# A change to a kernel

A Trainium2 kernel in raw Bass. Each change is traced through the code before it is run; then its result is given, and at the end why.

## The inputs

From the reference program:

~~~python
kernel_name = 'mk_gnn_ffn_d1_gnn_r8_648e0a'
~~~

The reference program's inputs, by name, type and shape:

~~~text
x: float32 [6250, 256]
src: int32 [106250]
dst: int32 [106250]
L0_gnn_Wq: float32 [256, 25]
L0_gnn_bq: float32 [25]
L0_gnn_Wk: float32 [256, 25]
L0_gnn_bk: float32 [25]
L0_ffn_gamma: float32 [256]
L0_ffn_beta: float32 [256]
L0_ffn_Wr: float32 [256, 8]
L0_ffn_br: float32 [8]
L0_ffn_W1: float32 [8, 256, 512]
L0_ffn_b1: float32 [8, 512]
L0_ffn_W2: float32 [8, 512, 256]
L0_ffn_b2: float32 [8, 256]
~~~

## The kernel

This version passes the check below. Parts that the changes do not touch are left out, as marked.

~~~python
import concourse.bass as bass
from concourse import mybir
from contextlib import ExitStack
F32 = mybir.dt.float32
BF16 = mybir.dt.bfloat16
F16 = mybir.dt.float16
I32 = mybir.dt.int32
I16 = mybir.dt.int16
U32 = mybir.dt.uint32
ALU = mybir.AluOpType
ACT = mybir.ActivationFunctionType
X_AXIS = mybir.AxisListType.X
XY_AXIS = mybir.AxisListType.XY
AT_LEAST = "sem-ge"
P = 128
N = 6250
D = 256
S = 25
# ... lines 19 to 44 left out
ROW = D + 1 + S
# ... lines 46 to 51 left out
PIECES = [(c * CH, (c + 1) * CH) for c in range(NCH - 1)] + [(NT - CH, NT - CH + SPLIT), (NT - CH + SPLIT, NT)]
NP = len(PIECES)
EARLY_STEPS = 9
ITEMS_AFTER = 4
ICOLS = 81
ITEMS = P * ICOLS
TBITS = 128
NULL = NULL_H + TBITS * (NG - 1)
BIG = 1e30
DK = 5.0
CAP = 6528
ST = 256
MROW = D + 4
ECOLS = CAP // P
LCOLS = NE * ECOLS
EARLY = 4
FCOLS = 176 + 2 * EARLY
XN_BASE = 0
XN_ROW0 = ST
XN_ROWS = XN_ROW0 + NT * P
FIRST_PART = 4
MAXBLK = 2 * N // ST + NE + EARLY
CHBLK = 2 * CH
PAIRS = 2 * CH
OUT_ROWS = N + ST
def build(nc, x, src, dst, Wq, bq, Wk, bk, gamma, beta, Wr, br, W1, b1, W2, b2, out):
    ctx = ExitStack()
    with ctx:
        def sb(name, shape, dt=F32):
            return ctx.enter_context(nc.sbuf_tensor(name, shape, dt))
        def sem(name):
            return ctx.enter_context(nc.semaphore(name))
        ctx.enter_context(nc.allow_non_contiguous_dma(reason="small columns of weights"))
        rows_dram = nc.dram_tensor("rows_dram", (NT * P, ROW), F32, kind="Internal").ap()
        item_dram = nc.dram_tensor("item_dram", (2 * ITEMS,), I16, kind="Internal").ap()
        dst_dram = nc.dram_tensor("dst_dram", (NG * GE,), I16, kind="Internal").ap()
        xn_dram = nc.dram_tensor("xn_dram", (XN_ROWS, MROW), F32, kind="Internal").ap()
        acc = sb("acc", [P, NTX, ROW])
        nm_all = sb("nm_all", [P, NTX])
        item_row = sb("item_row", [1, 2 * ITEMS], I16)
        srccol = sb("srccol", [P, NG, G], I32)
        ident = sb("ident", [P, P])
        tri = sb("tri", [P, P], BF16)
        ones = sb("ones", [P, P])
        ones_b = sb("ones_b", [P, P], BF16)
        iota8 = sb("iota8", [P, NE])
        ecap = sb("ecap", [P, NE])
# ... lines 99 to 105 stand in the diff
        wrg = sb("wrg", [P, 2, NE])
        lbias = sb("lbias", [P, NE])
        gcol = sb("gcol", [P, 2])
        bcol = sb("bcol", [P, 2])
        epsc = sb("epsc", [P, 3])
        arena_b = sb("arena_b", [P, 9816])
        kT = arena_b[:, 0:NTX * P]
        k4 = arena_b[:, NTX * P:NTX * P + 2 * CH * P].rearrange("p (b u j s) -> p b u j s", b=2, u=CH, j=G)
        krow = arena_b[:, 8200:8200 + NT * S].rearrange("p (t s) -> p t s", t=NT)
        dstb = arena_b[:, 6400:7424].bitcast(I16).rearrange("p (n e) -> p n e", n=XSLOTS)
        sc = arena_b[:, 7424:8448].rearrange("p (b n) -> p b n", b=2)
        probT = arena_b[:, 8448:8448 + G * 3 * HP].rearrange("p (j n) -> p j n", j=G)
        probT_ends = arena_b[:, 8448:8448 + G * 3 * HP].rearrange("p (j x n) -> p j x n", j=G, x=3)[:, :, 0:3:2, :]
        win_node = sb("win_node", [P, 2 * NTX])
        w1s = arena_b[:, 0:2048].rearrange("p (e c h) -> p e c h", e=2, c=2)
        w2s = arena_b[:, 2048:4096].rearrange("p (e c d) -> p e c d", e=2, c=4)
        b2b = arena_b[:, 4096:6144].rearrange("p (e d) -> p e d", e=NE)
        b1c = arena_b[:, 9722:9722 + 4 * NE]
        filled = arena_b[:, 9754:9754 + 2 * EARLY]
        known = arena_b[:, 9762:9762 + 2 * EARLY]
        offset = arena_b[:, 9770:9770 + 2 * EARLY]
        none_e = arena_b[:, 9778:9778 + 2 * EARLY]
        cnt_e = arena_b[:, 9786:9787]
# ... lines 129 to 136 stand in the diff
        dst16 = arena_a[:, 4500:4500 + 512].bitcast(I16)
        xlT = arena_a[:, 5100:5100 + 512].rearrange("p (b c n) -> p b c n", b=2, c=2)
        diag = arena_a[:, 5700:5700 + 4 * GP].bitcast(BF16).rearrange("p (k q) -> p k q", k=8)
        win2 = arena_a[:, 6600:6600 + 4 * NTX].rearrange("p (k h) -> p k h", k=2)
        xg = arena_a[:, 0:XSLOTS * 2 * G * ROW].rearrange("p (n r) -> p n r", r=ROW)
        xrows = arena_a[:, 4528:4528 + 2 * MROW].rearrange("p (k r) -> p k r", k=2)
        xT = arena_a[:, 5056:5568].rearrange("p (c n) -> p c n", c=2)
        hT = arena_a[:, 5568:6592].rearrange("p (m n) -> p m n", m=4)
        ybuf = arena_a[:, 6592:7104].rearrange("p (k d) -> p k d", k=2)
        ysum = arena_a[:, 7104:7616].rearrange("p (k d) -> p k d", k=2)
        cntb = arena_a[:, 9100:9100 + 4 * NG].rearrange("p (k g) -> p k g", k=4)
        incl = arena_a[:, 10000:10000 + 2 * NG].rearrange("p (k g) -> p k g", k=2)
        basef = arena_a[:, 10420:10420 + 2 * NG].rearrange("p (k g) -> p k g", k=2)
        first = arena_a[:, 10840:10840 + 2 * NG].rearrange("p (k g) -> p k g", k=2)
        stepw = arena_a[:, 11260:11260 + 2 * NG].rearrange("p (k g) -> p k g", k=2)
        gsel = arena_a[:, 11680:11680 + NG]
        g128 = arena_a[:, 11900:11900 + NG]
        zerog = arena_a[:, 12110:12110 + NG]
        tail = arena_a[:, 7000:7000 + 2 * MROW].rearrange("p (k r) -> p k r", k=2)
        reach = arena_a[:, 8000:8000 + 2 * NG].rearrange("p (k g) -> p k g", k=2)
        itemidx = arena_a[:, 8500:8500 + ICOLS]
        xr = arena_a[:, 9100:9100 + CH * D].rearrange("p (u d) -> p u d", u=CH)
        rows = arena_a[:, 10892:10892 + CH * MROW].rearrange("p (u r) -> p u r", u=CH)
        betas = arena_a[:, 12400:12400 + 2 * P].rearrange("p (h n) -> p h n", h=2)
        xnT = sb("xnT", [P, 2, 2, P])
        lbase = xnT[:, :, :, :].rearrange("p b c n -> p (b c n)")[:, 0:LCOLS]
        chthr = sb("chthr", [P, 1])
        chend = sb("chend", [P, 1])
        chi = sb("chi", [P, 1], I32)
        kc = sb("kc", [P, BLK])
        segf = sb("segf", [1, NCH])
        segl = sb("segl", [1, NCH], I32)
        segh = sb("segh", [1, NCH], I32)
        relcol = arena_b[:, 9704:9704 + CH + 1]
        cbase = arena_b[:, 9714:9714 + NCH]
        iota16 = arena_b[:, 9500:9500 + LCOLS // 2].bitcast(I16)
        ab = sb("ab", [P, 4, P], F16)
        bb = sb("bb", [P, 4, LCOLS], F16)
        ltok = sb("ltok", [P, LCOLS])
        lflatf = arena_a[:, 0:FCOLS]
        lnone = arena_a[:, FCOLS:2 * FCOLS]
        lflat = arena_a[:, 2 * FCOLS:3 * FCOLS].bitcast(I32)
        st = sb("st", [P, 2, CH, 6])
        mv = sb("mv", [P, 2, CH, 2])
        lnv = sb("lnv", [P, 2, CH])
        rstd = sb("rstd", [P, 2, CH])
        ghl = sb("ghl", [P, 2, 2], I32)
        ghb = sb("ghb", [P, 2, 2], I32)
        span = sb("span", [P, 2, 2], I32)
        vals = sb("vals", [P, 4, 2])
        icode = arena_a[:, 7530:7530 + 2 * ICOLS].rearrange("p (x c) -> p x c", x=2)
        ivalid = arena_a[:, 7692:7692 + 2 * ICOLS].rearrange("p (x c) -> p x c", x=2)
        ilist = arena_a[0:ICOLS, 7856:7856 + P].bitcast(I16).rearrange("c (x p) -> c x p", x=2)
# ... lines 190 to 196 stand in the diff
        nmo = sb("nmo", [P, 2])
        nbias = sb("nbias", [P, 2])
        alpha = sb("alpha", [P, 2])
        rl = sb("rl", [P, CH])
        lg = sb("lg", [P, CH, NE])
        top = sb("top", [P, CH, NE])
        topi = sb("topi", [P, CH, NE], U32)
        idxf = sb("idxf", [P, CH, 2])
        oh = sb("oh", [P, 2, CH, NE])
        asg = sb("asg", [P, CH + 1, NE], BF16)
        tdiff = sb("tdiff", [P, CH])
        ex = sb("ex", [P, CH])
        den2 = sb("den2", [P, CH])
        w0 = sb("w0", [P, CH])
        ebase = sb("ebase", [P, NE])
        slotv = sb("slotv", [P, CH, NE])
        slotp = sb("slotp", [P, 2, CH, NE])
        slotf = sb("slotf", [P, 2, CH])
        slots = sb("slots", [P, 2, CH], I32)
        scol = sb("scol", [P, 2, CH])
        spart = sb("spart", [P, 2, CH])
        cnt_i = sb("cnt_i", [1, NE], I32)
        nst_i = sb("nst_i", [1, NE], I32)
        nst_f = sb("nst_f", [1, NE])
        zero8 = sb("zero8", [1, NE])
        eend_f = sb("eend_f", [1, NE])
# ... lines 223 to 232 stand in the diff
        score_bank = pb[4]
        score_pairs = score_bank[:, :].rearrange("p (h o n) -> p o h n", h=2, o=2)
        sums_bank = [pb[3], pb[1]]
        hidden_bank = [pb[1], pb[2], pb[5], pb[6]]
        early_bank = [pb[5], pb[6], pb[5], pb[6]]
        s_cst = sem("s_cst"); s_zero = sem("s_zero"); s_wl = sem("s_wl"); s_wq = sem("s_wq")
        s_x = [sem(f"s_x{i}") for i in range(NCH)]; s_edge = sem("s_edge")
        s_id = sem("s_id"); s_win = sem("s_win"); s_d16 = sem("s_d16"); s_d16w = sem("s_d16w"); s_grpd = sem("s_grpd"); s_gs = sem("s_gs")
        s_ci = sem("s_ci"); s_rawf = sem("s_rawf"); s_et = sem("s_et"); s_ec = sem("s_ec")
        s_eng0 = sem("s_eng0")
        s_v0 = sem("s_v0"); s_grp = sem("s_grp"); s_grpb = sem("s_grpb"); s_iw = sem("s_iw"); s_ir = sem("s_ir")
        s_st = sem("s_st"); s_mv = sem("s_mv"); s_ln = sem("s_ln"); s_rs = sem("s_rs"); s_xl = sem("s_xl"); s_xp = sem("s_xp")
        s_tp = sem("s_tp"); s_kr = sem("s_kr"); s_kb = sem("s_kb"); s_k4 = sem("s_k4"); s_e2 = sem("s_e2"); s_ln2 = sem("s_ln2"); s_r2 = sem("s_r2"); s_ev = sem("s_ev"); s_qk = sem("s_qk"); s_kt = sem("s_kt")
        s_z = sem("s_z"); s_qks = sem("s_qks"); s_q = sem("s_q"); s_m0 = sem("s_m0"); s_rw = sem("s_rw"); s_code = sem("s_code")
        s_it = sem("s_it")
        s_idx = [sem(f"s_idx{i}") for i in range(XSLOTS)]
        s_db = [sem(f"s_db{i}") for i in range(XSLOTS)]
        s_g = [sem(f"s_g{i}") for i in range(XSLOTS)]
        s_qs = sem("s_qs"); s_qt = sem("s_qt"); s_qTs = sem("s_qTs"); s_kts = sem("s_kts"); s_mask = sem("s_mask")
        s_pz = sem("s_pz"); s_sc = sem("s_sc"); s_om = sem("s_om"); s_nb = sem("s_nb")
        s_ms = sem("s_ms"); s_p = sem("s_p"); s_al = sem("s_al"); s_pt = sem("s_pt"); s_pts = sem("s_pts")
        s_pv = sem("s_pv"); s_acc = sem("s_acc")
        tk_v = sem("tk_v"); tk_a = sem("tk_a"); tk_p = sem("tk_p"); tk_g = sem("tk_g"); tk_s = sem("tk_s")
        a_x = sem("a_x"); a_o = sem("a_o"); a_rw = sem("a_rw"); a_meta = sem("a_meta"); a_lgd = sem("a_lgd")
        a_ab = sem("a_ab"); a_lm = sem("a_lm"); a_ls = sem("a_ls"); a_lv = sem("a_lv")
        s_ch = sem("s_ch"); s_kc = sem("s_kc"); s_seg = sem("s_seg"); s_sg = sem("s_sg"); s_tk = sem("s_tk")
        a_v = sem("a_v"); a_wr = sem("a_wr"); a_lb = sem("a_lb"); a_x2 = sem("a_x2"); a_rl = sem("a_rl")
        a_st = sem("a_st"); a_mv = sem("a_mv"); a_ln = sem("a_ln"); a_rs = sem("a_rs")
        a_xn = sem("a_xn"); a_tp = sem("a_tp"); a_ev = sem("a_ev"); a_lg = sem("a_lg"); a_df = sem("a_df")
        a_ex = sem("a_ex"); a_as = sem("a_as"); a_pos = sem("a_pos"); a_slot = sem("a_slot")
        a_cnt = sem("a_cnt"); a_tail = sem("a_tail"); e_b1 = sem("e_b1"); e_b2 = sem("e_b2"); e_c = sem("e_c"); e_l = sem("e_l"); e_i = sem("e_i")
        b_w = [sem(f"b_w{i}") for i in range(2)]
        b_c = sem("b_c"); b_lf = sem("b_lf"); b_ln = sem("b_ln"); b_lz = sem("b_lz"); b_lx = sem("b_lx"); b_v = sem("b_v"); b_rl = sem("b_rl"); b_eq = sem("b_eq"); b_ws = sem("b_ws")
        b_tl = sem("b_tl"); b_tok = sem("b_tok"); b_b1 = sem("b_b1"); b_xt = sem("b_xt"); b_xe = sem("b_xe")
        b_h = sem("b_h"); b_g = sem("b_g"); b_y = sem("b_y"); b_meta = sem("b_meta")
        b_ys = sem("b_ys"); b_yb = sem("b_yb"); b_sc = [sem(f"b_sc{i}") for i in range(2)]
        block = ctx.enter_context(nc.Block())
        def col(ap, i, n=1):
            return ap[:, bass.ds(i, n)]
        item_words = item_row[:, :].bitcast(I32)
        def kept(eng, value, low, high):
            return eng.snap(eng.to_reg(value), donate=True, min_val=low, max_val=high)
        def item_reader(eng, k):
            words, known = {}, {}
            def word(x, a):
                w = x * (ITEMS // 2) + a // 2
                if w not in words:
# ... lines 280 to 285 left out
            def tiles(x, a):
# ... lines 287 to 292 left out
            return window, tiles, group
# ... lines 294 to 303 left out
        def counter(eng, k):
            known = {}
            def number(a, times=1):
                if (a, times) not in known:
                    known[a, times] = times * (4 * k + a) if isinstance(k, int) else eng.to_reg(k * (4 * times) + a * times)
                return known[a, times]
            return number
# ... lines 311 to 322 left out
        def made(i):
# ... lines 324 to 326 left out
            return bank[:, 0:(t1 - t0) * 2 * S].rearrange("p (u s) -> p u s", s=2 * S)
# ... lines 328 to 331 left out
        def _(sp):
# ... lines 333 to 372 left out
            def quad(k):
                number = counter(sp, k)
                _, _, group = item_reader(sp, k)
                for s in range(XSLOTS):
# ... lines 377 to 379 left out
                    sp.wait_ge(s_mask, number(s + 1))
# ... lines 381 to 426 left out
        def _(g):
            def cst(ins):
                ins.then_inc(s_cst, 1)
# ... lines 430 to 503 left out
            with g.Fori(0, n_quads) as k:
                number = counter(g, k)
                for j in range(XSLOTS):
                    s = (PEEL + j) % XSLOTS
                    g.wait_ge(s_idx[s], g.to_reg(k * 32 + (32 if j < XSLOTS - PEEL else 64)))
                    g.wait_ge(s_pv, number(PEEL + j + 1))
# ... lines 510 to 542 left out
                g.dma_start(ybuf[:, k, :], W2[0:1, k * P:(k + 1) * P, :].rearrange("o p d -> p (o d)")).then_inc(b_sc[k], 16)
            gather_early(1)
            g.wait_ge(s_pv, n_items + XSLOTS)
            g.sem_inc(tk_g, 1)
            g.iota(lnone[:, :].rearrange("p (a b) -> p a b", b=2), [[0, FCOLS // 2], [P, 2]], base=XN_BASE + 1, channel_multiplier=1,
                   allow_small_or_imprecise_dtypes=True).then_inc(b_ln, 1)
            g.wait_ge(a_o, 32 * (NCH - 1))
            for i in range(EARLY):
                if i + 2 < EARLY:
                    gather_early(i + 2)
                else:
                    if i + 2 == EARLY:
                        g.wait_ge(a_rw, 16 + 16 * NCH)
                    gather_block(i + 3, i + 2)
                for k in range(2):
                    scatter_rows(i, k)
            g.wait_ge(a_o, 32 * NCH + 16)
            g.wait_ge(b_c, 1)
            def add_rows(e):
                lo, hi = expert_ends(g, e)
                landed = g.to_reg(lo * 16 + 16)
                with g.Fori(lo, hi) as i:
                    gather_block(g.to_reg(i + 3), g.to_reg(i + 2))
                    for k in range(2):
                        g.wait_ge(b_sc[k], landed)
                        g.sem_inc(tk_g, 1)
                    for k in range(2):
                        scatter_rows(i, k)
            with g.Fori(0, NE) as e:
                add_rows(e)
        @block.vector
        def _(v):
            v.memset(raw_i[96:P, 0, :], 0).then_inc(s_zero, 1)
            v.memset(raw_i[96:P, 1, :], PAD_DST).then_inc(s_zero, 1)
            v.memset(acc[96:P, NT - 1, 0:D], 0.0).then_inc(s_zero, 1)
            v.memset(acc[:, 0:NT, D:W1COLS], 1.0).then_inc(s_v0, 1)
            v.memset(k4[:, :, :, :, S:BAND], 0.0).then_inc(s_v0, 1)
            v.memset(bkcol[:, :], 0.0).then_inc(s_v0, 1)
            v.memset(qs[:, :, :, :], 0.0).then_inc(s_v0, 1)
            v.memset(epsc[:, 0:1], EPS).then_inc(s_v0, 1)
            v.memset(epsc[:, 1:2], EPS * EPS).then_inc(s_v0, 1)
            v.memset(epsc[:, 2:3], 1.0).then_inc(s_v0, 1)
            v.memset(zero8[:, :], 0.0).then_inc(s_v0, 1)
            v.memset(asg[:, :, :], 0.0).then_inc(s_v0, 1)
            v.memset(eend[:, :], EARLY).then_inc(s_v0, 1)
            v.memset(zerog[:, :], 0.0).then_inc(s_v0, 1)
            v.memset(icode[:, :, :], 0.0).then_inc(s_v0, 1)
            v.memset(kc[:, :], 0.0).then_inc(s_v0, 1)
# ... lines 591 to 597 stand in the diff
                if c >= POOL_FROM + 2:
                    v.wait_ge(s_xp, (c - 1 - POOL_FROM) * POOL_TILES)
                v.wait_ge(s_x[c], 64 if c == NCH - 1 else 32)
                for u in range(CH):
                    v.bn_stats(st[:, c % 2, u, :], acc[:, c * CH + u, 0:D]).then_inc(s_st, 1)
                v.wait_ge(s_st, CH * (c + 1))
                for u in range(CH):
                    v.bn_aggr(mv[:, c % 2, u, :], st[:, c % 2, u, :]).then_inc(s_mv, 1)
                v.wait_ge(s_mv, CH * (c + 1))
            def normalise_0(c):
                v.wait_ge(s_rs, c + 1)
                for u in range(CH if c < POOL_FROM else CH - POOL_TILES):
                    t = c * CH + u
                    v.tensor_scalar(acc[:, t, 0:D], acc[:, t, 0:D], mv[:, c % 2, u, 0:1], rstd[:, c % 2, u:u + 1],
                                    ALU.subtract, ALU.mult).then_inc(s_xl, 1)
            def add_biases(i):
                t0, t1 = PIECES[i]
                n = t1 - t0
                v.wait_ge(s_qk, t1)
                v.tensor_tensor(qz[:, t0:t1, :], made(i)[:, :, 0:S],
                                bqk[:, 0:S].unsqueeze(1).to_broadcast([P, n, S]), ALU.add).then_inc(s_z, 1)
                v.tensor_tensor(krow[:, t0:t1, :], made(i)[:, :, S:2 * S],
                                bqk[:, S:2 * S].unsqueeze(1).to_broadcast([P, n, S]), ALU.add).then_inc(s_kr, 1)
                v.wait_ge(s_z, i + 1)
                v.tensor_scalar(qz[:, t0:t1, :], qz[:, t0:t1, :], 40.0, None, ALU.min).then_inc(s_qks, 1)
            def tanh_0(i):
                t0, t1 = PIECES[i]
                v.wait_ge(s_r2, i + 1)
                v.tensor_scalar(acc[:, t0:t1, W1COLS:ROW], qz[:, t0:t1, :], -2.0, 1.0, ALU.mult, ALU.add).then_inc(s_q, 1)
            def windows():
                v.wait_ge(s_id, 11)
                v.wait_ge(s_win, 3)
                for r in range(4):
                    rows_of = slice(r * BLK, (r + 1) * BLK)
                    v.tensor_scalar(win_node[rows_of, :], win2[rows_of, r % 2, :], float((r // 2) * (HALF - HP)), None, ALU.add)\
                        .then_inc(s_win, 1)
                v.tensor_scalar(tok[HP:P, :], tok[HP:P, :], float(HALF - HP), None, ALU.add).then_inc(s_win, 1)
            def group_values():
                v.wait_ge(s_edge, 64)
                dg = raw_i[0:GP, 1, :].rearrange("p (h n) -> p h n", h=2)
                v.tensor_reduce(ghl[0:GP, 0, :], dg, axis=X_AXIS, op=ALU.max).then_inc(s_eng0, 1)
                v.tensor_reduce(ghl[0:GP, 1, :], dg, axis=X_AXIS, op=ALU.min).then_inc(s_eng0, 1)
                v.wait_ge(s_eng0, 2)
                v.tensor_scalar(ghb[0:GP, :, :], ghl[0:GP, :, :], 5, None, ALU.arith_shift_right).then_inc(s_eng0, 1)
                v.wait_ge(s_eng0, 3)
                top_, low_ = ghb[0:GP, 0, :], ghb[0:GP, 1, :]
                v.scalar_tensor_tensor(out=span[0:GP, 0, :], in0=top_, scalar=float(NBLK - 1), in1=low_,
# ... lines 645 to 659 left out
            def group_lists():
# ... lines 661 to 664 left out
                v.wait_ge(s_v0, 17)
# ... lines 666 to 767 left out
            v.wait_ge(s_v0, 17)
# ... lines 769 to 791 left out
            def edge_mask(b, s, window, a, loaded):
                v.wait_ge(s_db[s], loaded)
                v.sem_inc(tk_v, 1)
                for x_ in range(2):
                    rows_of = slice(HP * x_, HP * x_ + HP)
                    ins = v.tensor_scalar(mask[rows_of, b, :], dstb[rows_of, s, :], win_node[rows_of, bass.ds(window(x_, a), 1)],
                                          -BIG, ALU.not_equal, ALU.mult)
                ins.then_inc(s_mask, 1)
            def maximum(b, tiles, a, number, first=False):
                if not first:
                    v.wait_ge(s_ms, number(a))
                    v.sem_inc(tk_v, 1)
                for r in range(4):
                    ins = v.tensor_copy(nmo[quarters[r], b:b + 1], nm_all[quarters[r], bass.ds(tiles(r // 2, a)[r % 2], 1)])
                ins.then_inc(s_om, 1)
                v.wait_ge(s_om, number(a + 1))
                v.wait_ge(s_sc, number(a + 1))
# ... lines 809 to 812 left out
                v.wait_ge(s_nb, number(a + 1))
                v.sem_inc(tk_v, 1)
                for r in range(4):
                    ins = v.tensor_copy(nm_all[quarters[r], bass.ds(tiles(r // 2, a)[r % 2], 1)], nbias[quarters[r], b:b + 1])
                ins.then_inc(s_ms, 1)
            def add_sums(b, tiles, a, made, before):
# ... lines 819 to 821 left out
                for r in range(4):
                    rows_of = quarters[r]
                    mine = acc[rows_of, bass.ds(tiles(r // 2, a)[r % 2], 1), 0:W1COLS].rearrange("p o d -> p (o d)")
                    ins = v.scalar_tensor_tensor(out=mine, in0=mine, scalar=alpha[rows_of, b:b + 1],
                                                 in1=sums_bank[b][rows_of, 0:W1COLS], op0=ALU.mult, op1=ALU.add)
                ins.then_inc(s_acc, 1)
            number = counter(v, 0)
            window, tiles, _ = item_reader(v, 0)
            edge_mask(0, 0, window, 0, 32)
            maximum(0, tiles, 0, number, first=True)
            edge_mask(1, 1, window, 1, 32)
            maximum(1, tiles, 1, number)
            edge_mask(0, 2, window, 2, 32)
            add_sums(0, tiles, 0, XSLOTS + 1, 2)
            def quad(k, ends=None, routes=None):
                number = counter(v, k)
                window, tiles, _ = item_reader(v, k)
                for j in range(4):
                    a = PEEL + j
                    maximum(a % 2, tiles, a, number)
# ... lines 842 to 844 left out
                    add_sums((a - 1) % 2, tiles, a - 1, number(a + XSLOTS), number(a + 1))
                    if ends is not None and j == 0:
                        v.wait_ge(s_acc, number(a + 2))
# ... lines 848 to 891 left out
            def route(c, last=False, placed=None):
                n = [0]
                def step(ins):
                    ins.then_inc(a_v, 1)
# ... lines 896 to 900 left out
                for u in range(CH):
                    ins = v.max(top[:, u, :], lg[:, u, :])
                step(ins)
                v.wait_ge(a_v, steps())
                v.tensor_tensor(tdiff[:, :], top[:, :, 1], top[:, :, 0], ALU.subtract).then_inc(a_df, 1)
                for u in range(CH):
                    ins = v.max_index(topi[:, u, :], top[:, u, :], lg[:, u, :])
                step(ins)
# ... lines 909 to 915 left out
                ins = v.tensor_tensor(asg[:, 0:CH, :], oh[:, 0, :, :], oh[:, 1, :, :], ALU.add)
                if last:
                    step(ins)
                    v.wait_ge(a_v, steps())
                    ins = v.tensor_scalar(asg[:, CH - 1, :], asg[:, CH - 1, :], vmask[:, :], None, ALU.mult)
                ins.then_inc(a_as, 1)
# ... lines 922 to 1002 left out
            _, tiles, _ = item_reader(v, n_quads)
# ... lines 1004 to 1007 left out
            add_sums(1, tiles, 1, v.to_reg(n_items + XSLOTS), v.to_reg(n_items + 1))
# ... lines 1009 to 1012 left out
            def choose_weights(e, one):
                v.scalar_tensor_tensor(out=weq[:, :], in0=metaA[:, :, 3], scalar=iota8[:, bass.ds(e, 1)], in1=metaA[:, :, 2],
                                       op0=ALU.is_equal, op1=ALU.mult).wait_op(b_meta, one, AT_LEAST).then_inc(b_eq, 1)
                v.wait_ge(b_eq, one)
                v.tensor_tensor(wsel[:, :], weq[:, :], metaA[:, :, 1], ALU.add).then_inc(b_ws, 1)
                v.tensor_copy(wtok[:, :], metaA[:, :, 0]).then_inc(b_tl, 1)
# ... lines 1019 to 1024 left out
            def weigh(k, half, landed):
                v.wait_ge(b_sc[k], landed)
                v.tensor_copy(tokB[:, k:k + 1], wtok[:, k:k + 1]).then_inc(b_tok, 1)
# ... lines 1028 to 1055 left out
            done = v.value_load(done_i[0:1, 0:1], min_val=0, max_val=2 * EARLY)
            v.wait_ge(a_ls, NCH)
            v.wait_ge(b_ln, 1)
            first_rows = ltok[:, bass.ds(done, 2)]
# ... lines 1060 to 1091 left out
            v.tensor_copy(lflatf[:, 2 * EARLY:2 * EARLY + ECOLS], ltok[:, bass.ds(done, ECOLS)]).then_inc(b_lf, 1)
# ... lines 1093 to 1114 left out
        def _(a):
            a.preload_act_table_set("natural_log_exp_and_others")
            for o, i in ((wqk[:, :, 0:S], Wq.rearrange("(c p) s -> p c s", p=P)),
                         (wqk[:, :, S:2 * S], Wk.rearrange("(c p) s -> p c s", p=P))):
                a.dma_start(o, i).then_inc(s_wq, 16)
            for o, i in ((bqk[:, 0:S], bq.partition_broadcast(P)),
                         (bqk[:, S:2 * S], bk.partition_broadcast(P)),
# ... lines 1122 to 1126 left out
            a.wait_ge(s_v0, 17)
            for j in range(G):
                a.dma_start(bkcol[j * BAND:j * BAND + S, :], bk.rearrange("(s o) -> s o", o=1)).then_inc(s_wl, 16)
# ... lines 1130 to 1145 left out
            def bands_0(i):
# ... lines 1147 to 1151 left out
                nc.scalar.copy(k4[:, c % 2, u:u + t1 - t0, :, 0:S],
                               made(i)[:, :, S:2 * S].unsqueeze(2).to_broadcast([P, t1 - t0, G, S])).then_inc(s_k4, 1)
# ... lines 1154 to 1156 left out
                    nc.scalar.activation(kT[:, (c * CH + o) * P:(c * CH + o + n) * P], bank[:, 0:n * P], ACT.Identity,
                                         bias=bkcol[:, :]).then_inc(s_kt, 1)
            def chunk_0(c):
                for u in range(CH):
                    t = c * CH + u
                    a.wait_ge(s_tp, t + 1)
                    if t >= 2:
                        a.wait_ge(s_qk, t - 1)
                    nc.scalar.copy(xlT[:, t % 2, :, :].rearrange("p c n -> p (c n)"), pb[t % 2][:, 0:D]).then_inc(s_ev, 1)
                    if u == 4 and c + 1 < NCH:
                        inverse_std(c + 1)
                    if u == 6 and c >= 1:
                        bands_0(c - 1)
                        exp_0(c - 1)
                    if u == 0 and c >= 2:
                        inverse_0(c - 2)
                    if u == 2 and c >= 3:
                        copy_keys(c - 3)
            def copy_sources(h):
                a.wait_ge(s_et, h + 1)
                nc.scalar.copy(srccol[:, h:NG:2, :].rearrange("p q j -> p j q"),
                               pb[6 + h][:, 0:G * GP].rearrange("p (j q) -> p j q", j=G)).then_inc(s_ec, 2)
            inverse_std(0)
            chunk_0(0)
            chunk_0(1)
            copy_sources(0)
            copy_sources(1)
            a.wait_ge(s_wl, 16 * 10)
            for c in range(2, NCH):
                chunk_0(c)
            inverse_0(NCH - 2)
            exp_0(NP - 2)
            inverse_0(NP - 2)
            bands_0(NP - 2)
            exp_0(NP - 1)
            inverse_0(NP - 1)
            bands_0(NP - 1)
            a.wait_ge(s_ir, 16)
            a.wait_ge(s_ec, 4)
            a.wait_ge(s_d16w, 16)
            _, tiles, group = item_reader(a, 0)
            load_sources(a, 0, group, 0)
            for c in range(NCH - 3, NCH):
                copy_keys(c)
            for s in range(PEEL):
                load_targets(a, s, group, s)
            a.wait_ge(s_m0, 1)
# ... lines 1204 to 1215 stand in the diff
                a.wait_ge(s_g[s], landed)
                a.sem_inc(tk_a, 1)
                nc.scalar.copy(qs[:, :, :, 0:S].rearrange("p j x d -> p x j d"), xg[:, s * 2 * G:(s + 1) * 2 * G, W1COLS:ROW]
                               .rearrange("p (x j) d -> p x j d", x=2)).then_inc(s_qs, 1)
            def copy_qT(done):
                a.wait_ge(s_qt, done)
                nc.scalar.copy(qT[:, :, :].rearrange("p x n -> p (x n)"), pb[0][:, 0:2 * P]).then_inc(s_qTs, 1)
            def exponentials(b, done):
                a.wait_ge(s_nb, done)
                nc.scalar.activation(sc[:, b, :], sc[:, b, :], ACT.Exp, bias=nbias[:, b:b + 1], scale=-1.0).then_inc(s_p, 1)
                nc.scalar.activation(alpha[:, b:b + 1], nmo[:, b:b + 1], ACT.Exp, bias=nbias[:, b:b + 1], scale=-1.0)\
                    .then_inc(s_al, 1)
            def copy_probs(b, done):
                a.wait_ge(s_pt, done)
                nc.scalar.copy(probT_ends[:, :, :, :], pb[2][:, :].rearrange("p (j x n) -> p j x n", j=G, x=2)).then_inc(s_pts, 1)
# ... lines 1231 to 1245 stand in the diff
                    route(routes)
                    next_rows(routes)
                between = {}
                if ends is not None:
                    between = {1: lambda: finished(ends)}
                if routes is not None:
                    between = {2: rows_out}
                number = counter(a, k)
                _, tiles, _ = item_reader(a, k)
                for j in range(4):
                    item(tiles, PEEL + j, number, a.to_reg(k * (32 * G) + 32 * G * ((PEEL + j) // XSLOTS + 1)), between.get(j))
                    if ends is not None and j == 1:
                        store_x2(ends)
            def load_x(c):
                lo = kept(a, c * HCH, 0, (NCH - 1) * HCH)
                rest = kept(a, c * HCH + (HALF + (CH - 1) * HP + KEEP) - ((c + 2) >> 3) * (HP - KEEP), 0, N - HP + KEEP)
                a.dma_start(xr[0:HP, :, :], x_tiles(x, lo, CH)).then_inc(a_x, 16)
                a.dma_start(xr[HP:P, 0:CH - 1, :], x_tiles(x, lo + HALF, CH - 1)).then_inc(a_x, 16)
                a.dma_start(xr[HP:LAST, CH - 1, :], x[bass.ds(lo + (HALF + (CH - 1) * HP), KEEP), :]).then_inc(a_x, 16)
                a.dma_start(xr[LAST:P, CH - 1, :], x[bass.ds(rest, HP - KEEP), :]).then_inc(a_x, 16)
            def store_x2(c):
                a.wait_ge(a_x2, CH * (c + 1))
                a.dma_start(x_tiles(out, c * HCH, CH), xr[0:HP, :, :]).then_inc(a_o, 16)
                a.dma_start(x_tiles(out, c * HCH + HALF, CH), xr[HP:P, :, :]).then_inc(a_o, 16)
            def store_normal(c):
                a.wait_ge(a_meta, c + 1)
                a.dma_start(xn_dram[bass.ds(c * CHROWS + XN_ROW0, CHROWS), :].rearrange("(u p) d -> p u d", p=P), rows[:, :, :]).then_inc(a_rw, 16)
            def finished(c):
                for h, (lo_, hi_) in enumerate(((0, FIRST_PART), (FIRST_PART, CH))):
                    a.wait_ge(a_mv, CH * c + hi_)
                    nc.scalar.activation(lnv[:, 0, lo_:hi_], mv[:, 0, lo_:hi_, 1], ACT.Ln, bias=epsc[:, 1:2], scale=1.0 + EPS)\
                        .then_inc(a_ln, 1)
                    a.wait_ge(a_ln, c * 2 + h + 1)
                    nc.scalar.activation(rstd[:, 0, lo_:hi_], lnv[:, 0, lo_:hi_], ACT.Exp, scale=-0.5).then_inc(a_rs, 1)
                    for u in range(lo_, hi_):
                        a.wait_ge(a_tp, c * CH + u + 1)
                        nc.scalar.copy(xnT[:, u % 2, :, :].rearrange("p c n -> p (c n)"), pb[u % 2][:, 0:D]).then_inc(a_ev, 1)
            def weights(c):
                a.wait_ge(a_df, c + 1)
                nc.scalar.activation(ex[:, :], tdiff[:, :], ACT.Exp).then_inc(a_ex, 1)
            def route(c):
                weights(c)
                store_normal(c)
            def next_rows(c):
                a.wait_ge(a_xn, CH * (c + 1))
                a.wait_ge(a_o, 32 * (c + 1))
                load_x(c + 1)
# ... lines 1293 to 1311 left out
            def bias_of(e, count):
                nc.scalar.copy(b1e[:, :], b1c[:, bass.ds(e * 4, 4)]).then_inc(b_b1, 1)
                a.wait_ge(b_b1, count)
                a.sem_inc(tk_a, 1)
            def gelus(banks, ready):
                for m in range(4):
                    a.wait_ge(b_h, ready[m])
                    nc.scalar.activation(hT[:, m, :], banks[m][:, 0:ST], ACT.Gelu, bias=b1e[:, m:m + 1]).then_inc(b_g, 1)
# ... lines 1320 to 1347 left out
        def _(pe):
            mm = nc.tensor.matmul
# ... lines 1350 to 1363 left out
            def products_0(t):
# ... lines 1365 to 1374 left out
                for h in range(2):
                    last = mm(bank[:, v0 * 2 * S:(v0 + 1) * 2 * S], xlT[:, t % 2, h, :], wqk[:, h, :],
                              start=h == 0, stop=h == 1, skip_group_check=True)
                last.then_inc(s_qk, 1)
            def keys_0(c):
                pe.wait_ge(s_k4, c + 1 if c < NCH - 1 else NP)
                if c:
                    pe.wait_ge(s_kt, 2 * c)
                for u in range(CH):
                    bank = pb[4][:, u * P:(u + 1) * P] if u < 4 else pb[5][:, (u - 4) * P:(u - 3) * P]
                    nc.tensor.transpose(bank, k4[:, c % 2, u, :, :].rearrange("p j s -> p (j s)"), ident[:, :])                        .then_inc(s_kb, 1)
            def chunk_0(c):
                transposes_0(c * CH)
                for u in range(CH):
                    if u + 1 < CH:
                        transposes_0(c * CH + u + 1)
                    products_0(c * CH + u)
            pe.wait_ge(s_wq, 32)
            chunk_0(0)
            chunk_0(1)
            pe.wait_ge(s_rawf, 1)
            for h in range(2):
                for j in range(G):
                    last = nc.tensor.transpose(pb[6 + h][:, j * GP:(j + 1) * GP],
                                               rawf[0:GP, (h * G + j) * P:(h * G + j + 1) * P], ident[0:GP, 0:GP])
                last.then_inc(s_et, 1)
            chunk_0(2)
            pe.wait_ge(s_grpd, 8)
            pe.wait_ge(s_ec, 4)
            for k in range(8):
                last = mm(pb[6 + k // 4][:, (k % 4) * GP:(k % 4 + 1) * GP], ones_b[0:GP, :], diag[0:GP, k, :], start=True, stop=True,
                          skip_group_check=True)
            last.then_inc(s_grpb, 1)
            for c in range(3, NCH):
                keys_0(c - 3)
                chunk_0(c)
                if c == 5:
                    pe.wait_ge(s_eng0, 20)
                    for x_ in range(2):
                        last = nc.tensor.transpose(pb[6][0:ICOLS, x_ * P:(x_ + 1) * P], icode[:, x_, :], ident[:, :])
                    last.then_inc(s_it, 1)
                    pe.wait_ge(s_ch, 5)
                    nc.tensor.transpose(pb[7][0:BLK, 0:P], kc[:, :], ident[:, :]).then_inc(s_kc, 1)
            for c in range(NCH - 3, NCH):
                keys_0(c)
            def q_transposes(done):
                pe.wait_ge(s_qs, done)
                for h in range(2):
# ... lines 1423 to 1433 stand in the diff
                for j in range(G):
                    last = nc.tensor.transpose(pb[2][:, j * P:(j + 1) * P], sc[:, b, j * P:(j + 1) * P], ident[:, :])
                last.then_inc(s_pt, 1)
            def sums(b, s, done, added):
                pe.wait_ge(s_pts, done)
                pe.wait_ge(s_acc, added)
                for j in range(G):
                    for x_ in range(2):
                        last = mm(sums_bank[b][:, 0:W1COLS], probT[:, j, HP * x_:HP * x_ + P],
                                  xg[:, (s * 2 + x_) * G + j, 0:W1COLS], start=j == 0 and x_ == 0, stop=j == G - 1 and x_ == 1)
                last.then_inc(s_pv, 1)
# ... lines 1445 to 1451 stand in the diff
            pe.sem_inc(s_pv, XSLOTS)
            pe.wait_ge(s_m0, 1)
            pe.wait_ge(a_wr, 4)
            for h in range(2):
                last = mm(pb[3][:, 0:NE], betas[:, h, :], wr[:, h, :], start=h == 0, stop=h == 1)
# ... lines 1457 to 1463 stand in the diff
                if ends is not None:
                    between = {1: lambda: chunk_logits(ends)}
                if routes is not None:
                    between = {2: lambda: chunk_lists(routes)}
                number = counter(pe, k)
                for j in range(4):
                    item(PEEL + j, number, between=between.get(j))
            def chunk_logits(c):
                finished(c)
                pe.wait_ge(a_lgd, c + 1)
                pe.sem_inc(tk_p, 1)
            def chunk_lists(c):
                positions(c)
                products(c)
            def transposes_a(c, u):
                pe.wait_ge(a_xn, c * CH + u + 1)
                for h in range(2):
                    last = nc.tensor.transpose(pb[u % 2][:, h * P:(h + 1) * P], rows[:, u, h * P:(h + 1) * P], ident[:, :])
                last.then_inc(a_tp, 1)
            def logits(c, u):
                pe.wait_ge(a_ev, c * CH + u + 1)
                for h in range(2):
                    last = mm(pb[2][:, u * NE:(u + 1) * NE], xnT[:, u % 2, h, :], wrg[:, h, :],
                              start=h == 0, stop=h == 1, skip_group_check=True)
                last.then_inc(a_lg, 1)
            def finished(c):
                transposes_a(c, 0)
                for u in range(1, CH):
                    transposes_a(c, u)
                    logits(c, u - 1)
                logits(c, CH - 1)
            def positions(c):
                flat = asg[:, :, :].rearrange("p u e -> p (u e)")
                width = (CH + 1) * NE
                pe.wait_ge(a_as, c + 1)
                at = pb[0][:, D:D + width]
                mm(at, tri[:, :], flat, start=True, stop=False, skip_group_check=True)
                for d in range(1, CH + 1):
                    last = mm(at[:, d * NE:width], ones_b[:, :], flat[:, 0:width - d * NE],
                              start=False, stop=d == CH, skip_group_check=True)
                last.then_inc(a_pos, 1)
            def products(c):
                for i in range(PAIRS):
                    pe.wait_ge(a_ab, c * PAIRS + i + 1)
                    mm(pb[2][:, 0:LCOLS], ab[:, i % 4, :], bb[:, i % 4, :], start=i == 0, stop=i == PAIRS - 1).then_inc(a_lm, 1)
            pe.wait_ge(s_seg, 2)
            with pe.Fori(0, NCH - 1) as c:
# ... lines 1511 to 1531 left out
            def hidden(banks, b, copied, reuse=None, part=range(4)):
                pe.wait_ge(b_xe, copied)
                for m in part:
                    if m >= 2 and reuse is not None:
                        pe.wait_ge(b_g, reuse[m - 2])
                    for c in range(2):
                        last = mm(banks[m][:, 0:ST], w1s[:, b, c, m * P:(m + 1) * P], xT[:, c, :], start=c == 0, stop=c == 1,
                                  skip_group_check=True)
                    last.then_inc(b_h, 1)
            def outputs(b, ready):
                for k2 in range(2):
                    for c in range(4):
                        if k2 == 0:
                            pe.wait_ge(b_g, ready[c])
                        last = mm(pb[3 + k2][:, 0:D], hT[:, c, k2 * P:(k2 + 1) * P], w2s[:, b, c, :],
# ... lines 1547 to 1607 left out
~~~

## The check

Each version is built for the chip and then run in the instruction-level simulator with its race detector on. The run must end, and the outputs must be finite and agree with the reference within bounds. A version can fail by a data race, a semaphore race, a deadlock, NaN or inf, wrong values, a read of memory that it has not written, or a refusal by the build. The simulator fills memory that was never written with NaN and refuses most reads of bytes that still belong to an earlier tile. The race detector takes semaphore waits and drains, with what follows from them, as order. Queue order serves between TensorE's matmuls and transposes, except in the row-tile case below; on another engine it does not order a compute instruction's write after an earlier compute instruction's read, whatever the distance. It also counts as data races, when nothing orders them, two engines on one PSUM bank and 32-partition quadrant, reads included; two matmuls from different row tiles of one tiling mode into one bank and quadrant; and two Pool instructions in which different Q7 cores both read or both write the same 16 partitions, the cores being counted from each operand's start partition. A wait on an engine's compute instruction covers its earlier compute instructions. Most reads of SBUF or PSUM bytes last written under another tensor's name are refused, padding included.

## Change 1, to the kernel above

~~~diff
--- before.py
+++ after.py
@@ -99,7 +99,6 @@
         tok = sb("tok", [P, NT])
         vmask = sb("vmask", [P, 1])
         wqk = sb("wqk", [P, 2, 2 * S])
-        bqk = sb("bqk", [P, 2 * S])
         bkcol = sb("bkcol", [P, 1])
         wr = sb("wr", [P, 2, NE])
         brb = sb("brb", [P, NE])
@@ -129,8 +128,12 @@
         done_f = arena_b[0:1, 9787:9788]
         done_i = arena_b[0:1, 9788:9789].bitcast(I32)
         done_b = arena_b[0:1, 9789:9789 + NE]
+        b1e = arena_b[:, 9806:9810]
+        weq = arena_b[:, 9810:9812]
+        wtok = arena_b[:, 9812:9814]
         gidx_e = arena_b[:, 9797:9797 + 2 * EARLY].bitcast(I32)
         arena_a = sb("arena_a", [P, 12712])
+        bqk = arena_a[:, 9024:9024 + 2 * S]
         qz = arena_a[:, 0:NT * S].rearrange("p (t s) -> p t s", t=NT)
         rawf = arena_a[:, 1300:1300 + 1024]
         raw_i = arena_a[:, 2400:2400 + 2048].bitcast(I32).rearrange("p (k n) -> p k n", k=2)
@@ -190,7 +193,7 @@
         n_max = sb("n_max", [1, 1])
         incl_i = sb("incl_i", [1, 2], I32)
         idx = sb("idx", [P, XSLOTS, 2, G], I32)
-        kts = sb("kts", [P, 2, P])
+        kts = sb("kts", [P, 2, 2, P])
         qs = sb("qs", [P, G, 2, BAND])
         qT = sb("qT", [P, 2, P])
         mask = sb("mask", [P, 2, GE], BF16)
@@ -223,10 +226,7 @@
         eend = sb("eend", [1, NE + 1], I32)
         metaA = sb("metaA", [P, 2, 4])
         wsel = sb("wsel", [P, 2])
-        weq = sb("weq", [P, 2])
-        wtok = sb("wtok", [P, 2])
         tokB = sb("tokB", [P, 2], I32)
-        b1e = sb("b1e", [P, 4])
         gidx = sb("gidx", [P, 2], I32)
         ps = ctx.enter_context(nc.psum_tensor("pb", [P, 8 * 512], F32))
         pb = [ps[:, i * 512:(i + 1) * 512] for i in range(8)]
@@ -591,7 +591,7 @@
             v.memset(segl[:, :], 0).then_inc(s_v0, 1)
             v.memset(ltok[:, :], 0.0).then_inc(s_v0, 1)
             v.memset(kT[:, NT * P:NTX * P], 0.0).then_inc(s_v0, 1)
-            v.memset(kts[:, :, :], 0.0).then_inc(s_v0, 1)
+            v.memset(kts[:, :, :, :], 0.0).then_inc(s_v0, 1)
             v.sem_inc(s_acc, 2)
             v.sem_inc(s_mask, PEEL)
             def statistics_0(c):
@@ -1204,12 +1204,12 @@
             a.wait_ge(s_pz, 1)
             a.wait_ge(s_kt, 2 * NCH)
             kT3 = kT[:, :].rearrange("p (t n) -> p t n", t=NTX)
-            def copy_keys_of(tiles, a_):
+            def copy_keys_of(b, tiles, a_):
                 for r in range(4):
                     cols = slice(r * BLK, (r + 1) * BLK)
                     for o in range(2):
                         band = slice((2 * o + r // 2) * BAND, (2 * o + r // 2 + 1) * BAND)
-                        ins = nc.scalar.copy(kts[band, o, cols],
+                        ins = nc.scalar.copy(kts[band, b, o, cols],
                                              kT3[band, bass.ds(tiles(r // 2, a_)[r % 2], 1), cols].rearrange("p o n -> p (o n)"))
                 ins.then_inc(s_kts, 1)
             def copy_q(s, landed):
@@ -1231,15 +1231,16 @@
             def item(tiles, a_, number, landed, between=None):
                 copy_q(a_ % XSLOTS, landed)
                 exponentials((a_ - 1) % 2, number(a_))
-                copy_keys_of(tiles, a_)
                 copy_qT(number(a_ + 1))
                 copy_probs((a_ - 1) % 2, number(a_))
+                copy_keys_of((a_ + 1) % 2, tiles, a_ + 1)
                 if between is not None:
                     between()
             number = counter(a, 0)
-            copy_keys_of(tiles, 0)
+            copy_keys_of(0, tiles, 0)
             copy_q(0, 32 * G)
             copy_qT(1)
+            copy_keys_of(1, tiles, 1)
             item(tiles, 1, number, 32 * G)
             def quad(k, ends=None, routes=None):
                 def rows_out():
@@ -1423,11 +1424,11 @@
                     last = nc.tensor.transpose(pb[0][:, h * P:(h + 1) * P],
                                                qs[:, 2 * h:2 * h + 2, :, :].rearrange("p j x s -> p (j x s)"), ident[:, :])
                 last.then_inc(s_qt, 1)
-            def scores(done):
+            def scores(b, done):
                 pe.wait_ge(s_kts, done)
                 pe.wait_ge(s_qTs, done)
                 for o in range(2):
-                    last = mm(score_pairs[:, o, :, :], kts[:, o, :], qT[:, :, :], start=True, stop=True)
+                    last = mm(score_pairs[:, o, :, :], kts[:, b, o, :], qT[:, :, :], start=True, stop=True)
                 last.then_inc(s_sc, 1)
             def prob_transposes(b, done):
                 pe.wait_ge(s_p, done)
@@ -1445,7 +1446,7 @@
             def item(a, number, between=None):
                 q_transposes(number(a + 1))
                 prob_transposes((a - 1) % 2, number(a))
-                scores(number(a + 1))
+                scores(a % 2, number(a + 1))
                 sums((a - 1) % 2, (a - 1) % XSLOTS, number(a), number(a))
                 if between is not None:
                     between()
@@ -1457,7 +1458,7 @@
             last.then_inc(a_lb, 1)
             number = counter(pe, 0)
             q_transposes(1)
-            scores(1)
+            scores(0, 1)
             item(1, number)
             def quad(k, ends=None, routes=None):
                 between = {}
~~~

### Trace

1. Hunks in order.
 - `bqk` leaves its own tensor for `arena_a[:, 9024:9074]`.
 - `b1e`, `weq`, `wtok` move to `arena_b` columns 9806:9810, 9810:9812, 9812:9814.
 - `kts` grows from `[P, 2, P]` to `[P, 2, 2, P]`, and its memset follows.
 - ACT's `copy_keys_of` takes a buffer `b`. In `item` it moves behind `copy_probs` and prepares item `a_ + 1`. The peel gains a copy for item 1.
 - PE's `scores` takes `b`, which is `a % 2` in `item` and 0 in the peel.

2. Constants, read from the views. `xr` spans 9100 to 10892, so CH*256 = 1792 and CH = 7, NCH = 7, NT = 49. `dstb` starts at 6400, where `kT` ends, so NTX = 50. G = 4, BAND = 32, XSLOTS = 4 (loop stride 4), PEEL = 2, HP = 64, GE = 512. ROW = 282.

3. Does `bqk` meet another view of `arena_a`? `xg` ends at 4*2*4*282 = 9024, exactly where `bqk` starts. `itemidx` ends at 8581, `cntb` and `xr` start at 9100, and `bqk` ends at 9074. No printed view touches it. Its writers are still the ACT DMAs `(bqk[:, 0:S], bq.partition_broadcast(P))` and its pair, and the reader `add_biases` is unchanged. The vector wait for them is left out but guards the same DMAs. Disjoint.

4. The `arena_b` tail: `gidx_e` is 9797:9805, `done_b` ends at 9797, and the arena has 9816 columns. 9806:9814 has no other user. The writers (`choose_weights`, `bias_of`) keep their order and now write under the arena's name, so readers see bytes of the same tensor. A `[P,1]` fp32 bias from column 9806 on is 4-byte aligned and legal.

5. Space is tight and needs a sum, taking NG = 208 (106250 edges over GE = 512, rounded up).
 - Large: acc 56400, item_row 41472, arena_a 50848, arena_b 39264 = 187984.
 - Middle: bb 3264, srccol 3328, xnT 2048, mask 2048, ltok 1632, ab 1024, qs 1024, qT 1024, old kts 1024, ident/tri/ones/ones_b 1536 = 17952, running 205936.
 - The remaining small tensors come to about 5380, giving roughly 211316 before the change.
 - After: +1024 −200 −32 = 212108. Rounding each tensor up to 32 bytes adds about 692, giving 212800.
 - The usable size is 224 − 16 KiB, about 208 KiB. It fits by a few hundred bytes. Small builder constants could eat some of that, but nothing printed exceeds the limit.

6. Initialisation: the vector memsets on `s_v0` number 13 up to `kc`, then `segl`, `ltok`, `kT`, `kts`: 17. The one `kts` memset covers both buffers, and ACT's `a.wait_ge(s_v0, 17)` precedes any copy. The off-band zeros exist in buffer 1 as well, since both buffers receive the same band/column pattern. No NaN from unwritten bytes.

7. Parity and counts. ACT: keys 0 to buffer 0 (`s_kts` = 1); keys 1 to buffer 1 (2); `item(1)` keys 2 to buffer 0 (3). PE: `scores(0, 1)` reads buffer 0 on `s_kts` ≥ 1; `item(1)` reads buffer 1 on ≥ 2. In quad k, `a` = 2..5 and item 4k+a has parity `a % 2`; ACT wrote it in the preceding item under `(a_ + 1) % 2`. For k = 3, a = 2, item 14: keys came at k = 2, a = 5, buffer 0, count 15, and `number(3)` = 15. Equal. The last item 4n+1 is prepared in item 4n, count 4n+2. All increments come from ACT in one sequence, and the wait is a ≥ for the needed count, so no foreign increment can satisfy it early.

8. Can keys a+1 overwrite buffer `(a+1) % 2` while `scores(a-1)` reads it? Before the copy, the same ACT item ran `exponentials((a_ - 1) % 2, number(a_))`, which waits `s_nb` ≥ a. The vector reaches that increment after `v.wait_ge(s_sc, number(a + 1))` for item a−1, so `scores(a-1)` is complete. Item 1 writing buffer 0 sits behind `s_nb` ≥ 1, hence behind scores(0). The peel's write of buffer 1 has no earlier access but the memset. Ordered.

9. Did the old place of the copy guard something else? `scores(a)` overwrites bank 4, which the vector reads for a−1, and `copy_qT(a)` overwrites `qT`. Both lie behind the ACT wait on `s_nb` ≥ a, and PE's `s_qTs` wait for a+1 inherits it. `copy_probs(a-1)` waits `s_pt` ≥ a, from `prob_transposes(a-1)`, issued after `sums(a-2)`; MATMULs complete in program order in the Trainium skill's "TensorE: Matmul & The Clock Gate", so `probT` is free. These guards survive.

10. Deadlock? ACT in item a needs: the gather; `s_nb` a, from scores(a−1), whose keys and qT are already made; `s_qt` a+1, from `q_transposes(a)`, first in PE's item; `s_pt` a, from `prob_transposes(a-1)`, issued before `scores(a)`. Nothing ACT awaits ahead of the key copy needs keys a+1. The `between` callbacks keep their places relative to PE's. No cycle.

11. The last trip adds a read: item 4n+1 prepares item 4n+2, past the last one processed. Its word index is a//2 = 3 in the quad, inside `item_row` with its 5184 words per half. Null items likely follow, and tile 49 of `kT` is zeroed. The list-building code is left out. The keys copied are never used by any `scores`.

12. That extra copy also reads `kT`, columns 0:6400 of `arena_b`, where `w1s`, `w2s`, `b2b` load later. Could a load start too soon? If it waits on the final `s_pv`, or follows ACT's final `copy_probs`, the copy precedes it on ACT and is covered. A load gated on the `s_kts` count of item 4n+1 or on the last `s_sc` would not wait for that copy, and would race if it wrote the columns that the copy reads. The deciding lines are left out, so this stays an open risk, not a finding. The same holds for register use: two more item words live on ACT per quad.

13. Weighing: the riskiest new access in print is the early write of the other `kts` buffer, closed by `a.wait_ge(s_nb, done)` in `exponentials`. Parity, counts, aliases and space all come out. The residue is the dead read of `kT` at the tail and a small space margin. The forecast is a pass.

Verdict before the run: it passes the check (chance of passing: 77 in 100).

### Result

The version passed the check. It also gave the right result on a Trainium2 chip.

## Why change 1 passed

A near version was refused by the build:

~~~text
AssertionError: ran out of SBUF while allocating tensor eend (dt.int32[1, 9]); need 36B, have 0B (base=229344, top=229344)
  line 1606, in kernel: build(nc, *args)
  line 223, in build: eend = sb("eend", [1, NE + 1], I32)
  line 81, in sb: return ctx.enter_context(nc.sbuf_tensor(name, shape, dt))
~~~

From that version to this one:

~~~diff
--- before.py
+++ after.py
@@ -100,5 +100,4 @@
         vmask = sb("vmask", [P, 1])
         wqk = sb("wqk", [P, 2, 2 * S])
-        bqk = sb("bqk", [P, 2 * S])
         bkcol = sb("bkcol", [P, 1])
         wr = sb("wr", [P, 2, NE])
@@ -130,6 +129,10 @@
         done_i = arena_b[0:1, 9788:9789].bitcast(I32)
         done_b = arena_b[0:1, 9789:9789 + NE]
+        b1e = arena_b[:, 9806:9810]
+        weq = arena_b[:, 9810:9812]
+        wtok = arena_b[:, 9812:9814]
         gidx_e = arena_b[:, 9797:9797 + 2 * EARLY].bitcast(I32)
         arena_a = sb("arena_a", [P, 12712])
+        bqk = arena_a[:, 9024:9024 + 2 * S]
         qz = arena_a[:, 0:NT * S].rearrange("p (t s) -> p t s", t=NT)
         rawf = arena_a[:, 1300:1300 + 1024]
@@ -224,8 +227,5 @@
         metaA = sb("metaA", [P, 2, 4])
         wsel = sb("wsel", [P, 2])
-        weq = sb("weq", [P, 2])
-        wtok = sb("wtok", [P, 2])
         tokB = sb("tokB", [P, 2], I32)
-        b1e = sb("b1e", [P, 4])
         gidx = sb("gidx", [P, 2], I32)
         ps = ctx.enter_context(nc.psum_tensor("pb", [P, 8 * 512], F32))
~~~

The tightest place is SBUF space. `kts = sb("kts", [P, 2, 2, P])` adds 1024 bytes per partition. The near version has that growth but keeps `bqk`, `weq`, `wtok` and `b1e` as tensors of their own. Its build stops at `eend`: "need 36B, have 0B (base=229344, top=229344)".

From `eend` on, the near version still needs 36 + 32 + 8·5 + 16 = 124 bytes. Rounded up to 32 bytes per tensor, that is 288. Laying the four names over the arenas frees 200 + 8 + 8 + 16 = 232 bytes, or 320 rounded, so either way of counting fits.

The aliases are safe. `bqk = arena_a[:, 9024:9024 + 2 * S]` starts where `xg` ends and stops at 9074, before the views at 9100. The other three fill 9806 to 9814, after `gidx_e` (ends 9805), inside 9816 columns.

The second buffer is kept right by `a.wait_ge(s_nb, done)`. It precedes the copy for item a+1, and the vector has by then passed its `s_sc` wait for item a−1, which used the same buffer. The `s_nb` increment is left out, so that link is likely. The deciding rule, the space limit, comes from the message.

The trace in hindsight. The forecast was right, and steps 3 to 5 carry the real risk. Step 5 is false at "It fits by a few hundred bytes". From the message's full mark, the margin is 320 − 288 = 32 bytes with 32-byte rounding, or 232 − 124 = 108 without. By its own total of 212800, the near version would take 213120, past about 208 KiB; the build refused it. The estimate of "about 5380" for small tensors was a guess.

Steps 2, 3, 4, 6, 7 and 10 hold on recount. Steps 8 and 9 hold but lean on the left-out `s_nb` increment. The open doubts of steps 11 and 12, the dead item read and later loads over `kT`, rested on left-out lines; the check passed with them, and the chip gave the right result.

To carry over. When a change doubles a buffer in a nearly full SBUF and moves small tensors into arenas to pay for it, compare bytes added with bytes freed, rounding included, and check each new alias against its neighbouring views. Then find the wait that frees the second buffer before its rewrite.
